# A change to a kernel

A Trainium2 kernel in raw Bass. Each change is traced through the code before it is run; then its result is given, and at the end why.

## The inputs

From the reference program:

~~~python
kernel_name = 'mk_dlrm_tower_d1_rec_r8_2623c5'
~~~

The reference program's inputs, by name, type and shape:

~~~text
dense_ctx: float32 [512, 16]
ids: int32 [512, 40]
tbl_0: float32 [125000, 64]
tbl_1: float32 [12500, 64]
tbl_2: float32 [1000, 64]
tbl_3: float32 [1000, 64]
tbl_4: float32 [1000, 64]
tbl_5: float32 [125000, 64]
tbl_6: float32 [1250, 64]
tbl_7: float32 [12500, 64]
tbl_8: float32 [1250, 64]
tbl_9: float32 [12500, 64]
tbl_10: float32 [12500, 64]
tbl_11: float32 [125000, 64]
tbl_12: float32 [1000, 64]
tbl_13: float32 [12500, 64]
tbl_14: float32 [1250, 64]
tbl_15: float32 [12500, 64]
tbl_16: float32 [1250, 64]
tbl_17: float32 [1000, 64]
tbl_18: float32 [1250, 64]
tbl_19: float32 [1250, 64]
tbl_20: float32 [1250, 64]
tbl_21: float32 [1250, 64]
tbl_22: float32 [1250, 64]
tbl_23: float32 [1250, 64]
tbl_24: float32 [1000, 64]
tbl_25: float32 [1250, 64]
tbl_26: float32 [12500, 64]
tbl_27: float32 [1000, 64]
tbl_28: float32 [1000, 64]
tbl_29: float32 [1000, 64]
tbl_30: float32 [1250, 64]
tbl_31: float32 [1250, 64]
tbl_32: float32 [1000, 64]
tbl_33: float32 [1000, 64]
tbl_34: float32 [1000, 64]
tbl_35: float32 [1000, 64]
tbl_36: float32 [1000, 64]
tbl_37: float32 [1000, 64]
tbl_38: float32 [1250, 64]
tbl_39: float32 [1250, 64]
W_top1: float32 [796, 512]
b_top1: float32 [512]
W_top2: float32 [512, 256]
b_top2: float32 [256]
W_top3: float32 [256, 1]
L0_rec_W: float32 [780, 64, 64]
~~~

## The kernel

This version passes the check below.

~~~python
from contextlib import ExitStack
import concourse.bass as bass
from concourse import mybir
F32 = mybir.dt.float32
I32 = mybir.dt.int32
I16 = mybir.dt.int16
BF16 = mybir.dt.bfloat16
ALU = mybir.AluOpType
ACT = mybir.ActivationFunctionType
ROWS = 128
BANK = 512
FIELDS = 40
DIM = 64
BATCH = 512
DENSE = 16
CHUNKS = BATCH // ROWS
UNITS = FIELDS // 2
QUAD = 32
ROUND = 4
DUO_SLOTS = 3
PROD_ROUNDS = 4
PROD_SLOTS = PROD_ROUNDS * ROUND
LAG = 2
GATHER_SLOTS = 6
W_SLOTS = 8
PAIRED = 14
QUADS = (UNITS - PAIRED) // 2
BLOCK_ROUNDS = QUAD // 4
GATHER_LEAD = 8
GATHERED_FIRST = 3
def pair_index(i, j):
    return i * FIELDS - i * (i + 1) // 2 + (j - i - 1)
HOT_FIELDS = [2, 3, 4, 12, 17, 24, 27, 28]
HOT_UNITS = len(HOT_FIELDS) // 2
LANES = 128
PARTS = 3
FIELD_ORDER = HOT_FIELDS + [f for f in range(FIELDS) if f not in HOT_FIELDS]
def fields_of(u):
    return FIELD_ORDER[2 * u], FIELD_ORDER[2 * u + 1]
class Plan:
    def __init__(self):
        pairs = []
        for u in range(PAIRED):
            pairs += [("pair", k, u) for k in range(u)]
            if u % 4 == 3:
                pairs.append(("four", u - 3, u))
        full = len(pairs) // ROUND
        self.rounds = [pairs[i * ROUND:(i + 1) * ROUND] for i in range(full)]
        self.quad_start = []
        inside = pairs[full * ROUND:]
        for c in range(QUADS):
            u = PAIRED + 2 * c
            self.quad_start.append(len(self.rounds))
            inside.append(("pair", u, u + 1))
            if c == QUADS - 1:
                inside += [("own", u - 2, u - 1), ("own", u, u + 1)]
            elif u % 4 == 2 and u + 2 < UNITS:
                inside.append(("four", u - 2, u + 1))
            if len(inside) == ROUND:
                self.rounds.append(inside)
                inside = []
            for k in range(0, u, 2):
                self.rounds.append([("low", k, c), ("low", k + 1, c), ("high", k, c), ("high", k + 1, c)])
        assert not inside
        self.duos = [d for r in self.rounds for d in r]
        self.blocks = -(-len(self.rounds) // BLOCK_ROUNDS)
        assert len(self.rounds) == BLOCK_ROUNDS * (self.blocks - 1) + 1 and ROUND * 4 + DENSE == QUAD
        self.gather_after = self.gather_times()
        self.added = []
        for r in range(self.quad_start[0] + 2, len(self.rounds)):
            gathers = any(after >= ROUND * r for after in self.gather_after)
            if self.is_quad(r) and (not gathers or r % 2):
                self.added.append(r)
    def gather_times(self):
        parts = 2 * CHUNKS
        after = [0] * parts * GATHERED_FIRST
        first = HOT_UNITS + GATHERED_FIRST
        due = [max(0, self.transposed_at(u) - GATHER_LEAD) for u in range(first, UNITS)]
        at, u = 0, first
        while u < UNITS:
            pace = [(due[v - first] - at) / (v + 1 - u) for v in range(u, UNITS)]
            step = min(pace)
            end = u + pace.index(step)
            for n in range(parts * (end + 1 - u)):
                after.append(1 + int(at + step * n / parts))
            at, u = due[end - first], end + 1
        return after
    def is_quad(self, r):
        return self.rounds[r][0][0] == "low"
    def first_round(self, u):
        if u >= PAIRED:
            return self.quad_start[(u - PAIRED) // 2]
        return next(d for d, duo in enumerate(self.duos) if u in duo[1:]) // ROUND
    def transposed_at(self, u):
        if u < HOT_UNITS:
            return 0
        if u >= PAIRED:
            return ROUND * (self.first_round(u) - 2 + u % 2)
        return next(d for d, duo in enumerate(self.duos) if u in duo[1:])
    def tile_pairs(self, d, half):
        kind, k, c = self.duos[d]
        if kind == "own":
            a, b = fields_of(c if half else k)
            return ((b, a, slice(0, DIM)), None) if half else (None, (a, b, slice(0, DIM)))
        if kind == "four":
            upper, lower = fields_of(k + 2 * half), fields_of(k + 2 * half + 1)
            return (lower[1], lower[0], slice(0, DIM)), (upper[0], upper[1], slice(0, DIM))
        i = fields_of(k)[half]
        if kind == "pair":
            return tuple((i, j, slice(0, DIM)) for j in fields_of(c))
        part = slice(0, DIM // 2) if kind == "low" else slice(DIM // 2, DIM)
        u = PAIRED + 2 * c
        return tuple((i, j, part) for j in fields_of(u) + fields_of(u + 1))
    def place(self, d, half):
        r, n = divmod(d, ROUND)
        row = 4 * (r % BLOCK_ROUNDS)
        if not self.is_quad(r):
            row += 2 * (n // 2)
        return r // BLOCK_ROUNDS, 2 * (n % 2) + half, row
def dlrm_tower(nc, ids, hot_ids, lane_rows, tables, w1_in, w2_in, head_in, dense_in, w_in, identity, selector, out):
    plan = Plan()
    NBLK = plan.blocks
    H1 = w1_in.shape[2]
    H2 = w2_in.shape[2]
    M1, M2 = H1 // ROWS, H2 // ROWS
    with ExitStack() as ctx:
        def sb(name, shape, dt=F32):
            return ctx.enter_context(nc.sbuf_tensor(name, shape, dt))
        def psum(name, shape):
            return ctx.enter_context(nc.psum_tensor(name, shape, F32))
        def sem(name):
            return ctx.enter_context(nc.semaphore(name))
        ids_sb = sb("ids_sb", [ROWS, CHUNKS, FIELDS], I32)
        ident = sb("ident", [ROWS, ROWS])
        select = sb("select", [ROWS, 2, 2 * QUAD])
        per_lane = lane_rows.shape[1]
        lane_rows_sb = sb("lane_rows_sb", [LANES, per_lane])
        gathered = sb("gathered", [ROWS, GATHER_SLOTS, CHUNKS, 2 * DIM])
        x = sb("x", [ROWS, UNITS, BATCH])
        x_quad = sb("x_quad", [ROWS, 2 * QUADS, BATCH])
        w = sb("w", [ROWS, W_SLOTS, ROUND, ROWS])
        prod = sb("prod", [ROWS, PROD_SLOTS, 2, BATCH])
        zT = sb("zT", [ROWS, NBLK, BATCH])
        last_z = sb("last_z", [ROWS, BATCH])
        w1 = sb("w1", [ROWS, NBLK, H1])
        w2 = sb("w2", [ROWS, M1, H2])
        head = sb("head", [ROWS, M1 + 2 * M2])
        y_row = sb("y_row", [1, BATCH])
        hot = [prod[:, n // 2, n % 2, :].bitcast(BF16) for n in range(PROD_SLOTS)]
        hot += [x[:, u, :].bitcast(BF16) for u in range(HOT_UNITS, UNITS)]
        hot_tables = [prod[:, PROD_SLOTS - 1 - u, :, :] for u in range(HOT_UNITS)]
        hot_ids_sb = [prod[:, PROD_SLOTS - 1 - HOT_UNITS - u // 2, u % 2, :].bitcast(I16) for u in range(HOT_UNITS)]
        hot_rest = [x_quad[:, 2 * u:2 * u + 2, :] for u in range(QUADS)] + [zT[:, 0:2, :]]
        hot_last = [zT[:, 2 + u, :].bitcast(BF16) for u in range(HOT_UNITS)]
        assert HOT_UNITS * per_lane <= len(hot) and HOT_UNITS <= len(hot_rest) and 2 + HOT_UNITS < NBLK
        h1 = [prod[:, m // 2, m % 2, :] for m in range(M1)]
        h2 = [prod[:, M1 // 2 + m // 2, m % 2, :] for m in range(M2)]
        b1, b2, w3 = head[:, 0:M1], head[:, M1:M1 + M2], head[:, M1 + M2:M1 + 2 * M2]
        y_ps = psum("y_ps", [ROWS, DUO_SLOTS, 2, BANK])
        z_ps = psum("z_ps", [ROWS, BANK])
        t_ps = psum("t_ps", [ROWS, BANK])
        hot_ps = [y_ps[:, 2, 0, :], y_ps[:, 2, 1, :], y_ps[:, 1, 0, :], t_ps[:, :]][4 - HOT_UNITS:]
        h1_ps = [t_ps[:, :], y_ps[:, 0, 0, :], y_ps[:, 0, 1, :], y_ps[:, 1, 0, :]]
        h2_ps = [y_ps[:, 1, 1, :], y_ps[:, 2, 0, :]]
        out_ps = y_ps[0:1, 2, 1, :]
        assert M1 == len(h1_ps) and M2 == len(h2_ps)
        ids_loaded = sem("ids_loaded")
        ident_loaded = sem("ident_loaded")
        select_loaded = sem("select_loaded")
        head_loaded = sem("head_loaded")
        w1_loaded = sem("w1_loaded")
        dense_loaded = sem("dense_loaded")
        first_half_loaded = sem("first_half_loaded")
        lane_rows_loaded = sem("lane_rows_loaded")
        hot_ids_loaded = [sem(f"hot_ids_loaded{u}") for u in range(HOT_UNITS)]
        hot_tables_loaded = [sem(f"hot_tables_loaded{u}") for u in range(HOT_UNITS)]
        hot_ready = sem("hot_ready")
        rest_ready = sem("rest_ready")
        last_ready = sem("last_ready")
        hot_picked = sem("hot_picked")
        w_loaded = [sem(f"w_loaded{s}") for s in range(W_SLOTS)]
        unit_gathered = [sem(f"unit_gathered{s}") for s in range(GATHER_SLOTS)]
        unit_transposed = sem("unit_transposed")
        x_ready = sem("x_ready")
        quad_ready = sem("quad_ready")
        y_ready = sem("y_ready")
        prod_ready = sem("prod_ready")
        added = sem("added")
        summed = sem("summed")
        z_saved = sem("z_saved")
        last_copied = sem("last_copied")
        h1_summed = sem("h1_summed")
        h1_ready = sem("h1_ready")
        h2_summed = sem("h2_summed")
        h2_ready = sem("h2_ready")
        out_summed = sem("out_summed")
        out_ready = sem("out_ready")
        out_stored = sem("out_stored")
        block = ctx.enter_context(nc.Block())
        def upper(numbers):
            return numbers.bitcast(BF16)[:, :, 1::2]
        def copy_last(engine, m):
            for q in range(4):
                at = m * QUAD + ROUND * q
                engine.dma_start(zT[at:at + ROUND, NBLK - 1, :],
                                 last_z[q * QUAD:q * QUAD + ROUND, :]).then_inc(last_copied, 16)
        @block.sync
        def _(sp):
            for u in range(HOT_UNITS):
                sp.dma_start(hot_ids_sb[u],
                             hot_ids[u:u + 1, :].broadcast_to([LANES, 2 * BATCH])).then_inc(hot_ids_loaded[u], 16)
                if u == 0:
                    sp.wait_ge(hot_ids_loaded[0], 16)
            sp.dma_start(ident[:, :], identity).then_inc(ident_loaded, 16)
            for r in range(len(plan.rounds)):
                slot = r % W_SLOTS
                if r == 2:
                    sp.wait_ge(x_ready, 1)
                if r >= W_SLOTS:
                    sp.wait_ge(y_ready, ROUND * (r - W_SLOTS + 1))
                sp.dma_start(w[:, slot, :, :], w_in[:, ROUND * r:ROUND * (r + 1), :]).then_inc(w_loaded[slot], 16)
            sp.wait_ge(z_saved, NBLK)
            for m in range(M1 // 2):
                copy_last(sp, m)
            sp.wait_ge(out_ready, 1)
            sp.dma_start(out.rearrange("b o -> o b"), y_row[:, :]).then_inc(out_stored, 16)
            sp.wait_ge(out_stored, 16)
        @block.gpsimd
        def _(pool):
            pool.wait_ge(ids_loaded, 16)
            def gather(g):
                u, part = divmod(g, 2 * CHUNKS)
                s, c = divmod(part, CHUNKS)
                f = fields_of(u)[s]
                slot = u % GATHER_SLOTS
                if plan.gather_after[g - first]:
                    pool.wait_ge(prod_ready, plan.gather_after[g - first])
                if part == 0 and u >= HOT_UNITS + GATHER_SLOTS:
                    pool.wait_ge(unit_transposed, u - HOT_UNITS - GATHER_SLOTS + 1)
                nc.gpsimd.indirect_dma_start(
                    gathered[:, slot, c, s * DIM:(s + 1) * DIM], None, tables[f][:, :],
                    bass.IndirectOffsetOnAxis(ap=ids_sb[:, c, f:f + 1], axis=0),
                ).then_inc(unit_gathered[slot], 16)
            first = 2 * CHUNKS * HOT_UNITS
            g = first
            for r in range(len(plan.rounds)):
                while g - first < len(plan.gather_after) and plan.gather_after[g - first] < ROUND * (r + 1):
                    gather(g)
                    g += 1
                if r in plan.added:
                    for n in range(2):
                        low = (ROUND * r + n) % PROD_SLOTS
                        high = low + 2
                        pool.wait_ge(prod_ready, ROUND * r + n + 3)
                        nc.gpsimd.tensor_tensor(prod[:, low, :, :], prod[:, low, :, :], prod[:, high, :, :],
                                                ALU.add).then_inc(added, 1)
        @block.scalar
        def _(act):
            act.dma_start(ids_sb[:, :, :], ids).then_inc(ids_loaded, 16)
            act.dma_start(lane_rows_sb[:, :], lane_rows).then_inc(lane_rows_loaded, 16)
            half = per_lane // 2 * DIM
            for s, f in enumerate(fields_of(0)):
                act.dma_start(hot_tables[0][:, s, :half], tables[f][:, :half]).then_inc(first_half_loaded, 16)
            for s, f in enumerate(fields_of(0)):
                act.dma_start(hot_tables[0][:, s, half:], tables[f][:, half:]).then_inc(hot_tables_loaded[0], 16)
            act.wait_ge(hot_ids_loaded[0], 16)
            for u in range(1, HOT_UNITS):
                for s, f in enumerate(fields_of(u)):
                    act.dma_start(hot_tables[u][:, s, :], tables[f]).then_inc(hot_tables_loaded[u], 16)
            act.dma_start(select[:, :, :], selector).then_inc(select_loaded, 16)
            act.dma_start(head[:, :], head_in).then_inc(head_loaded, 16)
            for m in range(M1):
                act.dma_start(zT[(m + 1) * QUAD - DENSE:(m + 1) * QUAD, NBLK - 1, :],
                              dense_in).then_inc(dense_loaded, 16)
            def save_x(u):
                if u < HOT_UNITS:
                    act.wait_ge(hot_picked, u + 1)
                else:
                    act.wait_ge(unit_transposed, u - HOT_UNITS + 1)
                nc.scalar.copy(x[:, u, :], hot_ps[u] if u < HOT_UNITS else t_ps[:, :]).then_inc(x_ready, 1)
                if u >= PAIRED:
                    act.wait_ge(x_ready, u + 1)
                    for s in range(2):
                        for h in range(2):
                            n = 2 * (u % 2) + s
                            last = nc.scalar.copy(x_quad[n * QUAD:(n + 1) * QUAD, u - PAIRED - u % 2 + h, :],
                                                  x[s * DIM + h * QUAD:s * DIM + (h + 1) * QUAD, u, :])
                    last.then_inc(quad_ready, 1)
            def save_z(b):
                act.wait_ge(summed, BLOCK_ROUNDS * (b + 1))
                nc.scalar.copy(zT[:, b, :], z_ps[:, :]).then_inc(z_saved, 1)
            for r in range(len(plan.rounds)):
                for d in range(ROUND * r, ROUND * (r + 1)):
                    for u in range(UNITS):
                        if plan.transposed_at(u) == d:
                            save_x(u)
                if r == 12:
                    act.dma_start(w1[:, :, :], w1_in).then_inc(w1_loaded, 16)
                    act.dma_start(w2[:, :, :], w2_in).then_inc(w1_loaded, 16)
                if (r - LAG) % BLOCK_ROUNDS == BLOCK_ROUNDS - 1 and r >= LAG:
                    save_z((r - LAG) // BLOCK_ROUNDS)
            if (len(plan.rounds) - LAG) // BLOCK_ROUNDS < NBLK - 1:
                save_z(NBLK - 2)
            act.wait_ge(summed, len(plan.rounds))
            nc.scalar.copy(last_z[:, :], z_ps[:, :]).then_inc(z_saved, 1)
            act.wait_ge(z_saved, NBLK)
            for m in range(M1 // 2, M1):
                copy_last(act, m)
            act.wait_ge(head_loaded, 16)
            for m in range(M1):
                act.wait_ge(h1_summed, m + 1)
                nc.scalar.activation(h1[m], h1_ps[m], ACT.Relu, bias=b1[:, m:m + 1]).then_inc(h1_ready, 1)
            for m in range(M2):
                act.wait_ge(h2_summed, m + 1)
                nc.scalar.activation(h2[m], h2_ps[m], ACT.Relu, bias=b2[:, m:m + 1]).then_inc(h2_ready, 1)
            act.wait_ge(out_summed, 1)
            nc.scalar.copy(y_row[:, :], out_ps).then_inc(out_ready, 1)
        @block.vector
        def _(dve):
            def one_hot(u):
                dve.wait_ge(hot_ids_loaded[u], 16)
                for q in range(per_lane):
                    nc.vector.tensor_scalar(hot[per_lane * u + q], hot_ids_sb[u], lane_rows_sb[:, q:q + 1], None,
                                            ALU.is_equal).then_inc(hot_ready, 1)
            def split_rest(u):
                dve.wait_ge(hot_tables_loaded[u], 32)
                if u == 0:
                    dve.wait_ge(first_half_loaded, 32)
                nc.vector.tensor_tensor(hot_rest[u], hot_tables[u], upper(hot_tables[u]),
                                        ALU.subtract).then_inc(rest_ready, 1)
            def split_last(u):
                dve.wait_ge(rest_ready, u + 1)
                nc.vector.tensor_tensor(hot_last[u].rearrange("p (s n) -> p s n", s=2), hot_rest[u],
                                        upper(hot_rest[u]), ALU.subtract).then_inc(last_ready, 1)
            dve.wait_ge(lane_rows_loaded, 16)
            one_hot(0)
            split_rest(0)
            split_last(0)
            for u in range(1, HOT_UNITS):
                split_rest(u)
                one_hot(u)
                split_last(u)
            have = {"x": 0, "quads": 0}
            for d, (kind, k, c) in enumerate(plan.duos):
                r = d // ROUND
                if kind in ("low", "high"):
                    if c >= have["quads"]:
                        have["quads"] = c + 1
                        dve.wait_ge(quad_ready, 2 * have["quads"])
                    n = 2 * c if kind == "low" else 2 * c + 1
                    factor = x_quad[:, n:n + 1, :].broadcast_to([ROWS, 2, BATCH])
                else:
                    if c >= have["x"]:
                        have["x"] = c + 1
                        dve.wait_ge(x_ready, have["x"])
                    if kind == "own":
                        factor = x[:, k:k + 2, :]
                    elif kind == "pair":
                        factor = x[:, c:c + 1, :].broadcast_to([ROWS, 2, BATCH])
                dve.wait_ge(y_ready, d + 1)
                if d % ROUND == 0 and r >= PROD_ROUNDS:
                    dve.wait_ge(summed, r - PROD_ROUNDS + 1)
                if kind == "four":
                    nc.vector.tensor_tensor(prod[0:DIM, d % PROD_SLOTS, :, :], y_ps[0:DIM, d % DUO_SLOTS, :, :],
                                            x[0:DIM, k + 1:k + 4:2, :], ALU.mult)
                    nc.vector.tensor_tensor(prod[DIM:ROWS, d % PROD_SLOTS, :, :], y_ps[DIM:ROWS, d % DUO_SLOTS, :, :],
                                            x[DIM:ROWS, k:k + 3:2, :], ALU.mult).then_inc(prod_ready, 1)
                    continue
                nc.vector.tensor_tensor(prod[:, d % PROD_SLOTS, :, :], y_ps[:, d % DUO_SLOTS, :, :], factor,
                                        ALU.mult).then_inc(prod_ready, 1)
        @block.tensor
        def _(pe):
            def pick_rows(u, q, part):
                for s in range(2):
                    if part == PARTS - 1:
                        at = s * per_lane * DIM + q * DIM
                        weights = hot_last[u][:, at:at + DIM]
                    else:
                        weights = upper((hot_tables[u], hot_rest[u])[part])[:, s, q * DIM:(q + 1) * DIM]
                    last = nc.tensor.matmul(hot_ps[u][s * DIM:(s + 1) * DIM, :], weights,
                                            hot[per_lane * u + q][:, s * BATCH:(s + 1) * BATCH],
                                            start=q == 0 and part == 0,
                                            stop=q == per_lane - 1 and part == PARTS - 1)
                return last
            def pick_unit(u):
                if u:
                    pe.wait_ge(hot_tables_loaded[u], 32)
                    pe.wait_ge(rest_ready, u + 1)
                for q in range(per_lane):
                    if u == 0 and q % (per_lane // 2) == 0:
                        pe.wait_ge(first_half_loaded if q == 0 else hot_tables_loaded[0], 32)
                    pe.wait_ge(hot_ready, per_lane * u + q + 1)
                    pick_rows(u, q, 0)
                    if u:
                        pick_rows(u, q, 1)
                if u == 0:
                    pe.wait_ge(rest_ready, 1)
                    for q in range(per_lane):
                        pick_rows(0, q, 1)
                pe.wait_ge(last_ready, u + 1)
                for q in range(per_lane):
                    last = pick_rows(u, q, 2)
                last.then_inc(hot_picked, 1)
            def transpose_unit(u):
                turn = (u - HOT_UNITS) // GATHER_SLOTS + 1
                if u == HOT_UNITS:
                    pe.wait_ge(ident_loaded, 16)
                pe.wait_ge(unit_gathered[u % GATHER_SLOTS], 16 * 2 * CHUNKS * turn)
                pe.wait_ge(x_ready, u)
                for c in range(CHUNKS):
                    last = nc.tensor.transpose(t_ps[:, c * ROWS:(c + 1) * ROWS],
                                               gathered[:, u % GATHER_SLOTS, c, :], ident[:, :])
                last.then_inc(unit_transposed, 1)
            have = {"x": 0}
            def interact(d):
                kind, k, c = plan.duos[d]
                r = d // ROUND
                if d % ROUND == 0:
                    pe.wait_ge(w_loaded[r % W_SLOTS], 16 * (r // W_SLOTS + 1))
                need = (c if kind in ("own", "four") else k) + 1
                if d == 1:
                    need = max(need, HOT_UNITS - 1)
                if need > have["x"]:
                    pe.wait_ge(x_ready, need)
                    have["x"] = need
                if d >= DUO_SLOTS:
                    pe.wait_ge(prod_ready, d - DUO_SLOTS + 1)
                if kind == "four":
                    for half in range(2):
                        for side in range(2):
                            rows = slice((1 - side) * DIM, (2 - side) * DIM)
                            last = nc.tensor.matmul(
                                y_ps[side * DIM:(side + 1) * DIM, d % DUO_SLOTS, half, :],
                                w[rows, r % W_SLOTS, d % ROUND, half * DIM:(half + 1) * DIM],
                                x[rows, k + 2 * half + 1 - side, :], start=True, stop=True)
                    last.then_inc(y_ready, 1)
                    return
                for half in range(2):
                    rows = slice(half * DIM, half * DIM + DIM)
                    u = k + half if kind == "own" else k
                    last = nc.tensor.matmul(y_ps[:, d % DUO_SLOTS, half, :], w[rows, r % W_SLOTS, d % ROUND, :],
                                            x[rows, u, :], start=True, stop=True)
                last.then_inc(y_ready, 1)
            def sum_round(r):
                b, _, row = plan.place(ROUND * r, 0)
                quad = plan.is_quad(r)
                if row == 0 and b:
                    pe.wait_ge(z_saved, b)
                closes = row == QUAD - 4 or r == len(plan.rounds) - 1
                if r in plan.added:
                    pe.wait_ge(added, 2 * (plan.added.index(r) + 1))
                    duos = range(ROUND * r, ROUND * r + 2)
                else:
                    pe.wait_ge(prod_ready, ROUND * (r + 1))
                    duos = range(ROUND * r, ROUND * (r + 1))
                for d in duos:
                    for half in range(2):
                        _, q, row = plan.place(d, half)
                        last = nc.tensor.matmul(z_ps[q * QUAD:(q + 1) * QUAD, :],
                                                select[:, 1 if quad else 0, QUAD - row:2 * QUAD - row],
                                                prod[:, d % PROD_SLOTS, half, :],
                                                start=(r % BLOCK_ROUNDS == 0 and d < ROUND * r + 2),
                                                stop=closes and d >= duos[-1] - 1)
                last.then_inc(summed, 1)
            def layer1(m, blocks, first=False, last=False):
                for b in blocks:
                    rows = slice(m * QUAD, (m + 1) * QUAD) if b == NBLK - 1 else slice(0, ROWS)
                    done = nc.tensor.matmul(h1_ps[m], w1[rows, b, m * ROWS:(m + 1) * ROWS], zT[rows, b, :],
                                            start=first and b == blocks[0], stop=last and b == blocks[-1])
                return done
            for r in range(len(plan.rounds)):
                for d in range(ROUND * r, ROUND * (r + 1)):
                    for u in range(UNITS):
                        if plan.transposed_at(u) == d:
                            if u < HOT_UNITS:
                                pick_unit(u)
                            else:
                                transpose_unit(u)
                    interact(d)
                if r == LAG:
                    pe.wait_ge(select_loaded, 16)
                if r >= LAG:
                    sum_round(r - LAG)
            sum_round(len(plan.rounds) - LAG)
            pe.wait_ge(w1_loaded, 32)
            full = list(range(NBLK - 1))
            layer1(0, full[:-1], first=True)
            pe.wait_ge(z_saved, NBLK - 1)
            layer1(0, full[-1:])
            for r in range(len(plan.rounds) - LAG + 1, len(plan.rounds)):
                sum_round(r)
            for m in range(1, M1 - 1):
                layer1(m, full, first=True)
            pe.wait_ge(dense_loaded, 16 * M1)
            pe.wait_ge(last_copied, 16 * 4 * M1)
            for m in range(M1 - 1):
                layer1(m, [NBLK - 1], last=True).then_inc(h1_summed, 1)
            layer1(M1 - 1, [NBLK - 1], first=True)
            layer1(M1 - 1, full, last=True).then_inc(h1_summed, 1)
            for m in range(M2):
                for k in range(M1):
                    if m == 0:
                        pe.wait_ge(h1_ready, k + 1)
                    last = nc.tensor.matmul(h2_ps[m], w2[:, k, m * ROWS:(m + 1) * ROWS], h1[k],
                                            start=(k == 0), stop=(k == M1 - 1))
                last.then_inc(h2_summed, 1)
            pe.wait_ge(head_loaded, 16)
            for k in range(M2):
                pe.wait_ge(h2_ready, k + 1)
                last = nc.tensor.matmul(out_ps, w3[:, k:k + 1], h2[k], start=(k == 0), stop=(k == M2 - 1))
            last.then_inc(out_summed, 1)
def kernel(**inputs):
    import numpy as np
    import concourse.bacc as bacc
    from concourse.bass_utils import run_bass_kernel_spmd
    plan = Plan()
    identity = np.eye(ROWS, dtype=np.float32)
    selector = np.zeros((ROWS, 2, 2 * QUAD), np.float32)
    for e in range(ROWS):
        selector[e, 0, QUAD + e // DIM] = 1.0
        selector[e, 1, QUAD + e // QUAD] = 1.0
    W = np.asarray(inputs["L0_rec_W"])
    w_rows = np.zeros((ROWS, len(plan.duos), ROWS), np.float32)
    W_top1 = np.asarray(inputs["W_top1"])
    w1_rows = np.zeros((ROWS, plan.blocks, W_top1.shape[1]), np.float32)
    parts = [(m, slice(m * ROWS, (m + 1) * ROWS)) for m in range(W_top1.shape[1] // ROWS)]
    for d in range(len(plan.duos)):
        for half in range(2):
            b, q, row = plan.place(d, half)
            for side, pair in enumerate(plan.tile_pairs(d, half)):
                if pair is None:
                    continue
                i, j, part = pair
                p = pair_index(min(i, j), max(i, j))
                n = part.stop - part.start
                rows, at = (1 - side, half) if plan.duos[d][0] == "four" else (half, side)
                w_rows[rows * DIM:(rows + 1) * DIM, d, at * n:(at + 1) * n] = (W[p] if i < j else W[p].T)[:, part]
                if b < plan.blocks - 1:
                    w1_rows[q * QUAD + row + side, b] = W_top1[p]
                else:
                    for m, columns in parts:
                        w1_rows[m * QUAD + ROUND * q + row + side, b, columns] = W_top1[p, columns]
    pairs = FIELDS * (FIELDS - 1) // 2
    for m, columns in parts:
        w1_rows[(m + 1) * QUAD - DENSE:(m + 1) * QUAD, plan.blocks - 1, columns] = W_top1[pairs:, columns]
    def by_rows(a):
        a = np.asarray(a)
        return a.reshape(-1, ROWS, a.shape[-1] if a.ndim > 1 else 1).transpose(1, 0, 2)
    w2_rows = by_rows(inputs["W_top2"])
    head = np.concatenate([by_rows(inputs[n])[:, :, 0] for n in ("b_top1", "b_top2", "W_top3")], axis=1)
    nc = bacc.Bacc("TRN2", target_bir_lowering=False, num_devices=1)
    arrays = {}
    def given(name, array):
        array = np.ascontiguousarray(array)
        arrays[name] = array
        return nc.dram_tensor(name, array.shape, mybir.dt.from_np(array.dtype), kind="ExternalInput").ap()
    hot_rows = inputs[f"tbl_{HOT_FIELDS[0]}"].shape[0]
    per_lane = -(-hot_rows // LANES)
    lane_rows = np.arange(LANES * per_lane, dtype=np.float32).reshape(LANES, -1)
    hot_ids = np.ascontiguousarray(np.asarray(inputs["ids"])[:, HOT_FIELDS].T).view(np.int16)[:, ::2]
    hot_ids = hot_ids.reshape(HOT_UNITS, 2 * BATCH)
    assert LANES * per_lane < 2 ** 15
    def table(f):
        rows = np.asarray(inputs[f"tbl_{f}"])
        if f in HOT_FIELDS:
            rows = np.concatenate([rows, np.zeros((LANES * per_lane - len(rows), DIM), np.float32)])
            rows = rows.reshape(LANES, per_lane * DIM)
        return given(f"in_tbl_{f}", rows)
    tables = [table(f) for f in range(FIELDS)]
    ids = given("ids_rows", np.asarray(inputs["ids"]).reshape(CHUNKS, ROWS, FIELDS).transpose(1, 0, 2))
    out = nc.dram_tensor("out_0", (BATCH, 1), F32, kind="ExternalOutput").ap()
    dlrm_tower(nc, ids, given("hot_ids", hot_ids), given("lane_rows", lane_rows), tables, given("w1_rows", w1_rows), given("w2_rows", w2_rows), given("head_rows", head),
               given("dense_rows", np.asarray(inputs["dense_ctx"]).T), given("w_rows", w_rows),
               given("identity", identity), given("selector", selector), out)
    r = run_bass_kernel_spmd(nc, [arrays], core_ids=[0])
    return r.results[0]["out_0"]
~~~

## The check

Each version is built for the chip and then run in the instruction-level simulator with its race detector on. The run must end, and the outputs must be finite and agree with the reference within bounds. A version can fail by a data race, a semaphore race, a deadlock, NaN or inf, wrong values, a read of memory that it has not written, or a refusal by the build. The simulator fills memory that was never written with NaN and refuses most reads of bytes that still belong to an earlier tile. The race detector takes semaphore waits and drains, with what follows from them, as order. Queue order serves between TensorE's matmuls and transposes, except in the row-tile case below; on another engine it does not order a compute instruction's write after an earlier compute instruction's read, whatever the distance. It also counts as data races, when nothing orders them, two engines on one PSUM bank and 32-partition quadrant, reads included; two matmuls from different row tiles of one tiling mode into one bank and quadrant; and two Pool instructions in which different Q7 cores both read or both write the same 16 partitions, the cores being counted from each operand's start partition. A wait on an engine's compute instruction covers its earlier compute instructions. Most reads of SBUF or PSUM bytes last written under another tensor's name are refused, padding included.

## Change 1, to the kernel above

~~~diff
--- before.py
+++ after.py
@@ -33,6 +33,7 @@
 HOT_FIELDS = [2, 3, 4, 12, 17, 24, 27, 28]
 HOT_UNITS = len(HOT_FIELDS) // 2
 LANES = 128
+WARM_UP = 10
 PARTS = 3
 FIELD_ORDER = HOT_FIELDS + [f for f in range(FIELDS) if f not in HOT_FIELDS]
 def fields_of(u):
@@ -142,6 +143,7 @@
         prod = sb("prod", [ROWS, PROD_SLOTS, 2, BATCH])
         zT = sb("zT", [ROWS, NBLK, BATCH])
         last_z = sb("last_z", [ROWS, BATCH])
+        zeros = last_z[:, :].bitcast(BF16)
         w1 = sb("w1", [ROWS, NBLK, H1])
         w2 = sb("w2", [ROWS, M1, H2])
         head = sb("head", [ROWS, M1 + 2 * M2])
@@ -155,6 +157,7 @@
         assert HOT_UNITS * per_lane <= len(hot) and HOT_UNITS <= len(hot_rest) and 2 + HOT_UNITS < NBLK
         h1 = [prod[:, m // 2, m % 2, :] for m in range(M1)]
         h2 = [prod[:, M1 // 2 + m // 2, m % 2, :] for m in range(M2)]
+        batch_halves = [slice(0, BATCH // 2), slice(BATCH // 2, BATCH)]
         b1, b2, w3 = head[:, 0:M1], head[:, M1:M1 + M2], head[:, M1 + M2:M1 + 2 * M2]
         y_ps = psum("y_ps", [ROWS, DUO_SLOTS, 2, BANK])
         z_ps = psum("z_ps", [ROWS, BANK])
@@ -174,6 +177,7 @@
         lane_rows_loaded = sem("lane_rows_loaded")
         hot_ids_loaded = [sem(f"hot_ids_loaded{u}") for u in range(HOT_UNITS)]
         hot_tables_loaded = [sem(f"hot_tables_loaded{u}") for u in range(HOT_UNITS)]
+        zeros_ready = sem("zeros_ready")
         hot_ready = sem("hot_ready")
         rest_ready = sem("rest_ready")
         last_ready = sem("last_ready")
@@ -222,7 +226,7 @@
             sp.wait_ge(z_saved, NBLK)
             for m in range(M1 // 2):
                 copy_last(sp, m)
-            sp.wait_ge(out_ready, 1)
+            sp.wait_ge(out_ready, 2)
             sp.dma_start(out.rearrange("b o -> o b"), y_row[:, :]).then_inc(out_stored, 16)
             sp.wait_ge(out_stored, 16)
         @block.gpsimd
@@ -310,16 +314,18 @@
             for m in range(M1):
                 act.wait_ge(h1_summed, m + 1)
                 nc.scalar.activation(h1[m], h1_ps[m], ACT.Relu, bias=b1[:, m:m + 1]).then_inc(h1_ready, 1)
-            for m in range(M2):
-                act.wait_ge(h2_summed, m + 1)
-                nc.scalar.activation(h2[m], h2_ps[m], ACT.Relu, bias=b2[:, m:m + 1]).then_inc(h2_ready, 1)
-            act.wait_ge(out_summed, 1)
-            nc.scalar.copy(y_row[:, :], out_ps).then_inc(out_ready, 1)
+            for n, part in enumerate(batch_halves):
+                for m in range(M2):
+                    act.wait_ge(h2_summed, M2 * n + m + 1)
+                    nc.scalar.activation(h2[m][:, part], h2_ps[m][:, part], ACT.Relu,
+                                         bias=b2[:, m:m + 1]).then_inc(h2_ready, 1)
+            act.wait_ge(out_summed, 2)
+            nc.scalar.copy(y_row[:, batch_halves[1]], out_ps[:, batch_halves[1]]).then_inc(out_ready, 1)
         @block.vector
         def _(dve):
-            def one_hot(u):
+            def one_hot(u, chunks):
                 dve.wait_ge(hot_ids_loaded[u], 16)
-                for q in range(per_lane):
+                for q in chunks:
                     nc.vector.tensor_scalar(hot[per_lane * u + q], hot_ids_sb[u], lane_rows_sb[:, q:q + 1], None,
                                             ALU.is_equal).then_inc(hot_ready, 1)
             def split_rest(u):
@@ -333,12 +339,18 @@
                 nc.vector.tensor_tensor(hot_last[u].rearrange("p (s n) -> p s n", s=2), hot_rest[u],
                                         upper(hot_rest[u]), ALU.subtract).then_inc(last_ready, 1)
             dve.wait_ge(lane_rows_loaded, 16)
-            one_hot(0)
+            every = list(range(per_lane))
+            nc.vector.memset(zeros[:, :], 0.0).then_inc(zeros_ready, 1)
+            half = per_lane // 2
+            one_hot(0, every[:half])
             split_rest(0)
+            one_hot(0, every[half:])
             split_last(0)
             for u in range(1, HOT_UNITS):
+                early = 3 if u == 1 else 0
+                one_hot(u, every[:early])
                 split_rest(u)
-                one_hot(u)
+                one_hot(u, every[early:])
                 split_last(u)
             have = {"x": 0, "quads": 0}
             for d, (kind, k, c) in enumerate(plan.duos):
@@ -368,6 +380,8 @@
                     continue
                 nc.vector.tensor_tensor(prod[:, d % PROD_SLOTS, :, :], y_ps[:, d % DUO_SLOTS, :, :], factor,
                                         ALU.mult).then_inc(prod_ready, 1)
+            dve.wait_ge(out_summed, 1)
+            nc.vector.tensor_copy(y_row[:, batch_halves[0]], out_ps[:, batch_halves[0]]).then_inc(out_ready, 1)
         @block.tensor
         def _(pe):
             def pick_rows(u, q, part):
@@ -382,21 +396,28 @@
                                             start=q == 0 and part == 0,
                                             stop=q == per_lane - 1 and part == PARTS - 1)
                 return last
+            def warm_up():
+                pe.wait_ge(zeros_ready, 1)
+                for _ in range(WARM_UP):
+                    nc.tensor.matmul(y_ps[:, 0, 0, :], zeros[:, 0:ROWS], zeros[:, 0:BANK], start=True, stop=True)
             def pick_unit(u):
-                if u:
-                    pe.wait_ge(hot_tables_loaded[u], 32)
-                    pe.wait_ge(rest_ready, u + 1)
+                half = per_lane // 2
                 for q in range(per_lane):
-                    if u == 0 and q % (per_lane // 2) == 0:
-                        pe.wait_ge(first_half_loaded if q == 0 else hot_tables_loaded[0], 32)
+                    if q == 0:
+                        pe.wait_ge(hot_tables_loaded[u] if u else first_half_loaded, 32)
                     pe.wait_ge(hot_ready, per_lane * u + q + 1)
+                    if u == 0 and q < half:
+                        pick_rows(0, q, 0)
+                        continue
+                    if u == 0 and q == half:
+                        pe.wait_ge(hot_tables_loaded[0], 32)
+                        pe.wait_ge(rest_ready, 1)
+                        for before in range(half):
+                            pick_rows(0, before, 1)
+                    if q == 0:
+                        pe.wait_ge(rest_ready, u + 1)
                     pick_rows(u, q, 0)
-                    if u:
-                        pick_rows(u, q, 1)
-                if u == 0:
-                    pe.wait_ge(rest_ready, 1)
-                    for q in range(per_lane):
-                        pick_rows(0, q, 1)
+                    pick_rows(u, q, 1)
                 pe.wait_ge(last_ready, u + 1)
                 for q in range(per_lane):
                     last = pick_rows(u, q, 2)
@@ -468,6 +489,7 @@
                     done = nc.tensor.matmul(h1_ps[m], w1[rows, b, m * ROWS:(m + 1) * ROWS], zT[rows, b, :],
                                             start=first and b == blocks[0], stop=last and b == blocks[-1])
                 return done
+            warm_up()
             for r in range(len(plan.rounds)):
                 for d in range(ROUND * r, ROUND * (r + 1)):
                     for u in range(UNITS):
@@ -497,18 +519,26 @@
                 layer1(m, [NBLK - 1], last=True).then_inc(h1_summed, 1)
             layer1(M1 - 1, [NBLK - 1], first=True)
             layer1(M1 - 1, full, last=True).then_inc(h1_summed, 1)
-            for m in range(M2):
+            def layer2(n, m):
                 for k in range(M1):
-                    if m == 0:
+                    if n == 0 and m == 0:
                         pe.wait_ge(h1_ready, k + 1)
-                    last = nc.tensor.matmul(h2_ps[m], w2[:, k, m * ROWS:(m + 1) * ROWS], h1[k],
-                                            start=(k == 0), stop=(k == M1 - 1))
+                    last = nc.tensor.matmul(h2_ps[m][:, batch_halves[n]], w2[:, k, m * ROWS:(m + 1) * ROWS],
+                                            h1[k][:, batch_halves[n]], start=(k == 0), stop=(k == M1 - 1))
                 last.then_inc(h2_summed, 1)
+            def layer3(n):
+                for k in range(M2):
+                    pe.wait_ge(h2_ready, M2 * n + k + 1)
+                    last = nc.tensor.matmul(out_ps[:, batch_halves[n]], w3[:, k:k + 1], h2[k][:, batch_halves[n]],
+                                            start=(k == 0), stop=(k == M2 - 1))
+                last.then_inc(out_summed, 1)
+            layer2(0, 0)
+            layer2(0, 1)
+            layer2(1, 0)
             pe.wait_ge(head_loaded, 16)
-            for k in range(M2):
-                pe.wait_ge(h2_ready, k + 1)
-                last = nc.tensor.matmul(out_ps, w3[:, k:k + 1], h2[k], start=(k == 0), stop=(k == M2 - 1))
-            last.then_inc(out_summed, 1)
+            layer3(0)
+            layer2(1, 1)
+            layer3(1)
 def kernel(**inputs):
     import numpy as np
     import concourse.bacc as bacc
~~~

### Trace

1. Hunks in order.
   - `WARM_UP = 10`; `zeros`, a bf16 view of `last_z`, [128, 1024].
   - `batch_halves`: columns 0–255 and 256–511.
   - New semaphore `zeros_ready`; the SP wait on `out_ready` goes from 1 to 2.
   - ACT tail: layer-2 Relu by halves (`h2_ps`, `h2`, `h2_ready` to 4); `act.wait_ge(out_summed, 2)` and a copy of the second half of `out_ps`.
   - DVE head: memset of `zeros`; `one_hot` takes chunks and is reordered around `split_rest`.
   - DVE tail: copy of the first half of `out_ps` into `y_row`.
   - PE: `warm_up` into `y_ps[:, 0, 0, :]`; `pick_unit` reordered; layers 2 and 3 by halves.

2. Zeros. Do the warm-up reads find written bytes, under that name? `nc.vector.memset(zeros[:, :], 0.0).then_inc(zeros_ready, 1)` writes all 2048 bytes per partition of `last_z`, and PE does `pe.wait_ge(zeros_ready, 1)` first. The view bears the same tensor's name. The only later writer is `nc.scalar.copy(last_z[:, :], z_ps[:, :])` after `act.wait_ge(summed, len(plan.rounds))`, a PE increment issued long after the warm-up. That wait covers the warm-up reads and, through them, the memset. Closed.

3. Warm-up bank. The ten matmuls use weights [128, 128] and moving [128, 512] in bf16, one bank out, each with `start=True`. `hot_ps` with HOT_UNITS = 4 is `y_ps` (2,0), (2,1), (1,0) and `t_ps`, so it does not meet bank (0,0). The next writer is `interact(0)`, also PE, also starting fresh. DVE first reads the bank after `y_ready` 1. The values are zero and are overwritten; nothing is left open.

4. Sizes of the hot part. A table half `hot_tables[0][:, s, half:]` is 512 - half wide and is filled from per_lane·64 - half, so per_lane = 8 and half = 4 chunks. PROD_SLOTS = 16, so `hot` has 16 entries in prod slots 0–7, then 16 x units, 32 in all = 4·8. Ids lie in slots 11 and 10, tables in 15 to 12. The slots are disjoint.

5. DVE reorder. For unit 0: chunks 0–3, `split_rest(0)`, chunks 4–7, `split_last(0)`. For unit 1: chunks 0–2 (`early = 3`), `split_rest(1)`, chunks 3–7, `split_last(1)`. Units 2 and 3 have `early = 0`, so an empty list first. `hot_ready` still rises in chunk order: 4, 8, 11, 16, 24, 32. Unit 1's early outputs `hot[8..10]` are prod slots 4 and 5, used by nobody else at that time, and `one_hot` keeps its wait on the ids. `split_last` keeps its wait on `rest_ready`.

6. PE `pick_unit`. Could it wait in a circle with DVE, or read parts not yet made?
   - Unit 0, q = 0..3: waits `first_half_loaded` 32 and `hot_ready` 1..4, then part 0 over columns below 256, all loaded.
   - q = 4: waits `hot_ready` 5, `hot_tables_loaded[0]` 32 and `rest_ready` 1, then part 1 for chunks 0–3, then both parts of chunk 4. q = 7 waits `hot_ready` 8.
   - Unit 1, q = 0: table 32, `hot_ready` 9, `rest_ready` 2; DVE reaches both without PE.
   - Part 2 waits `last_ready` u + 1.

   The one `start=True` per column half is q = 0, part 0, issued first there; all 24 products per half are still issued once. No circle and no missing term.

7. Layer 2, first half. `layer2(0, 0)` waits `h1_ready` 1..4, writes `h2_ps[0][:, 0:256]`, increments `h2_summed` to 1. `layer2(0, 1)` writes `h2_ps[1][:, 0:256]`, making 2. Banks are `y_ps` (1,1) and (2,0). ACT waits `h2_summed` 1 and reads `h2_ps[0][:, 0:256]`; waits 2 and reads `h2_ps[1][:, 0:256]`. Each read follows its own sums.

8. Layer 2, second half of m = 0. Next on PE is `layer2(1, 0)`, which writes `h2_ps[0][:, 256:512]`. What holds it behind ACT's read of `h2_ps[0][:, 0:256]`? The only wait inside is `if n == 0 and m == 0: pe.wait_ge(h1_ready, k + 1)`, skipped for n = 1. `pe.wait_ge(head_loaded, 16)` and `layer3(0)` with its `h2_ready` waits are issued after it. So nothing orders the two. The halves are disjoint bytes, but 512 fp32 are one 2 KiB bank, and both accesses span all four quadrants. The Trainium skill's PSUM page says TensorE writing while ScalarE reads the same bank and quadrant is a collision even at disjoint columns. In time they can overlap too: ACT is released when sum 1 is done, while PE has four matmuls of (0,1) and four of (1,0) to run. The suspicion is confirmed.

9. `layer2(1, 1)`. It writes bank (2,0) after `layer3(0)`, whose waits `h2_ready` 1 and 2 cover both ACT reads of the first half. This pair is ordered; step 8's is not.

10. Layer 3. `layer3(0)` makes `out_summed` 1; DVE then copies `out_ps[:, 0:256]` in bank (2,1). `layer3(1)` writes columns 256–511 of that bank, quadrant 0, after `h2_ready` 3 and 4, which come from ACT only. PE never waits on `out_ready`, so DVE's read and this write are unordered. ACT's copy after `out_summed` 2 and DVE's copy are also two readers of one bank with no order between them. Two more conflicts of the same kind.

11. Output and semaphores. The two copies write disjoint halves of `y_row`, each increments `out_ready` once, and SP waits for the full 2, which either order meets alike. `h2_summed` and `out_summed` rise from PE alone, `h2_ready` from ACT alone. `start=True` on a second half clears bits but not the finished first half's data, as the PSUM page states, so no sum is lost that way.

12. Ranking. No hang, unwritten read or illegal operand shows. The ACT read of `h2_ps[0]` against `layer2(1, 0)` lacks any order on every schedule; the `out_ps` pairs come later. The expected failure is a PSUM bank conflict reported as a data race.

Verdict before the run: it fails with a data race (chance of passing: 3 in 100).

### Result

The version failed with a data race.

~~~text
PsumBankConflict: PSUM bank conflict (core 0): Activation READ(y_ps) and the earlier PE WRITE(y_ps) both use PSUM bank 3, partitions 0-31, and nothing orders them: the earlier instruction is PE instruction #1026 and engine Activation is only synchronized with PE instructions through #1018.
Prior Instruction I-2821 :  PE Matmult out=[dt.float32@y_ps_set+1792:[[3072, 128], [1, 256]]] in=[dt.float32@prod_set+1792:[[16384, 128], [1, 256]], dt.float32@w2_set+768:[[1024, 128], [1, 128]]] start_tensor_calc=False stop_tensor_calc=True tile_size=(128, 128) tile_position=(0, 0)  update:S[h2_summed]++1
Current Instruction I-860 : ACT Activation wait:S[h2_summed]>=1 out=[dt.float32@prod_set+2048:[[16384, 128], [1, 256]]] in=[dt.float32@y_ps_set+1536:[[3072, 128], [1, 256]], dt.float32@head_set+4:[[8, 128], [1, 1]], 1, 0] func=ActivationFunctionType.Relu  update:S[h2_ready]++1
~~~

## Trying a fix

Step 8 found it: the reported PE write, columns 256–511 of bank 3 at `y_ps_set+1792`, is the end of `layer2(1, 0)`; ACT's wait for `h2_summed` 1 covers only PE #1018. Step 10's `out_ps` pairs repeat the slip. Each later half needs its own bank.

~~~diff
--- before.py
+++ after.py
@@ -165,7 +165,7 @@
         hot_ps = [y_ps[:, 2, 0, :], y_ps[:, 2, 1, :], y_ps[:, 1, 0, :], t_ps[:, :]][4 - HOT_UNITS:]
         h1_ps = [t_ps[:, :], y_ps[:, 0, 0, :], y_ps[:, 0, 1, :], y_ps[:, 1, 0, :]]
-        h2_ps = [y_ps[:, 1, 1, :], y_ps[:, 2, 0, :]]
-        out_ps = y_ps[0:1, 2, 1, :]
-        assert M1 == len(h1_ps) and M2 == len(h2_ps)
+        h2_ps = [y_ps[:, 1, 1, :], y_ps[:, 2, 0, :], y_ps[:, 0, 0, :], y_ps[:, 0, 1, :]]
+        out_ps = [y_ps[0:1, 2, 1, :], t_ps[0:1, :]]
+        assert M1 == len(h1_ps) and 2 * M2 == len(h2_ps)
         ids_loaded = sem("ids_loaded")
         ident_loaded = sem("ident_loaded")
@@ -318,8 +318,8 @@
                 for m in range(M2):
                     act.wait_ge(h2_summed, M2 * n + m + 1)
-                    nc.scalar.activation(h2[m][:, part], h2_ps[m][:, part], ACT.Relu,
+                    nc.scalar.activation(h2[m][:, part], h2_ps[M2 * n + m][:, part], ACT.Relu,
                                          bias=b2[:, m:m + 1]).then_inc(h2_ready, 1)
             act.wait_ge(out_summed, 2)
-            nc.scalar.copy(y_row[:, batch_halves[1]], out_ps[:, batch_halves[1]]).then_inc(out_ready, 1)
+            nc.scalar.copy(y_row[:, batch_halves[1]], out_ps[1][:, batch_halves[1]]).then_inc(out_ready, 1)
         @block.vector
         def _(dve):
@@ -382,5 +382,5 @@
                                         ALU.mult).then_inc(prod_ready, 1)
             dve.wait_ge(out_summed, 1)
-            nc.vector.tensor_copy(y_row[:, batch_halves[0]], out_ps[:, batch_halves[0]]).then_inc(out_ready, 1)
+            nc.vector.tensor_copy(y_row[:, batch_halves[0]], out_ps[0][:, batch_halves[0]]).then_inc(out_ready, 1)
         @block.tensor
         def _(pe):
@@ -524,5 +524,5 @@
                     if n == 0 and m == 0:
                         pe.wait_ge(h1_ready, k + 1)
-                    last = nc.tensor.matmul(h2_ps[m][:, batch_halves[n]], w2[:, k, m * ROWS:(m + 1) * ROWS],
+                    last = nc.tensor.matmul(h2_ps[M2 * n + m][:, batch_halves[n]], w2[:, k, m * ROWS:(m + 1) * ROWS],
                                             h1[k][:, batch_halves[n]], start=(k == 0), stop=(k == M1 - 1))
                 last.then_inc(h2_summed, 1)
@@ -530,5 +530,5 @@
                 for k in range(M2):
                     pe.wait_ge(h2_ready, M2 * n + k + 1)
-                    last = nc.tensor.matmul(out_ps[:, batch_halves[n]], w3[:, k:k + 1], h2[k][:, batch_halves[n]],
+                    last = nc.tensor.matmul(out_ps[n][:, batch_halves[n]], w3[:, k:k + 1], h2[k][:, batch_halves[n]],
                                             start=(k == 0), stop=(k == M2 - 1))
                 last.then_inc(out_summed, 1)
~~~

The later halves move to `y_ps` (0,0), (0,1) and `t_ps`, so no reader shares a bank with a later write or with the other copy. The risk is reuse of layer-1 banks; `layer2(0, 0)` waits for all four `h1_ready` increments first, which ends ACT's reads of them. No bank, semaphore or count is added, so a pass is likely. Chance of passing: 93 in 100.

The patched version passed the check.

The pass confirms that the later halves' new banks remove the reported pair; it was not run on a chip. The patch cures the fault and gives up no overlap. "Each later half needs its own bank" overstates: a PE wait on `h2_ready` before `layer2(1, 0)` would also order that pair. "No reader shares a bank with a later write" omits ACT's layer-1 reads, which are ordered. No run tested the `out_ps` hunks alone.

## Why change 1 failed

The rule, from the check and the PSUM page, is that two engines on one bank and quadrant need an order, even at disjoint columns. Splitting by batch half parted the bytes, not the bank. Before the change, the layer-2 sums went to each `h2_ps[m]` once over the whole batch, and nothing wrote that bank after ACT's read.

A run on a chip would be harmed if the two overlap: the page reports PSUM_COLLISION and wrong reads. Not run.

The trace in hindsight. The forecast was right. Step 8 decided it, and it named the very pair. Step 10's further conflicts in the `out_ps` bank are not named by the message, which reports another pair; the patched version lacks them, since `out_ps` becomes y_ps (2,1) for the first half and `t_ps` for the second. The result does not test the reordered `pick_unit` and the warm-up by itself, but the patched version keeps both and passes the check.

To carry over. When a layer's PSUM output is split by columns so that two engines reach different parts, either a reader beside TensorE's next write or two readers, check whether the parts lie in one bank and quadrant and whether a wait orders the two accesses.
